# A change to a kernel

A Trainium2 kernel in Tile for eight cores. Each change is traced through the code before it is run; then its result is given, and at the end why.

## The inputs

From the reference program:

~~~python
kernel_name = 'mk_hybrid_d1_jaxref_r8_02353d'
~~~

The reference program's inputs, by name, type and shape, before any split over the cores:

~~~text
L0_attn_a_u: bfloat16 [16, 256, 128]
L0_attn_a_A_log: bfloat16 [64]
L0_attn_a_D: bfloat16 [128]
L0_attn_a_C_re: bfloat16 [128, 64]
L0_attn_a_C_im: bfloat16 [128, 64]
L0_attn_a_log_dt: bfloat16 [128]
L0_attn_b_W_attn: bfloat16 [768, 128]
L0_attn_b_W_proj: bfloat16 [128, 512]
L0_ffn_Wg: bfloat16 [128, 8]
L0_ffn_bg: bfloat16 [8]
L0_ffn_W1: bfloat16 [8, 128, 256]
L0_ffn_b1: bfloat16 [8, 256]
L0_ffn_W2: bfloat16 [8, 256, 128]
L0_ffn_b2: bfloat16 [8, 128]
~~~

## The kernel

This version passes the check below.

~~~python
import math
import ml_dtypes
import numpy as np
import concourse.bass as bass
import concourse.tile as tile
from concourse import mybir
BF = mybir.dt.bfloat16
F32 = mybir.dt.float32
U32 = mybir.dt.uint32
I32 = mybir.dt.int32
PEAK = 38.0
ACT = mybir.ActivationFunctionType
ALU = mybir.AluOpType
AX = mybir.AxisListType
PE = mybir.EngineType.PE
ENG = mybir.EngineType
bf16 = ml_dtypes.bfloat16
def input_shard_spec():
    return {"L0_attn_a_u": (("core_a", "core_b", "hbm"), None, None)}
def _tables():
    k = np.arange(256)[:, None].astype(np.float64)
    l = np.arange(256)[None, :].astype(np.float64)
    ang = (2 * k + 1) * (2 * l + 1) * np.pi / 1024
    sym = np.stack([np.cos(ang), np.sin(ang)], 0)
    cs = sym.transpose(1, 0, 2).reshape(128, 2, 2, 256)
    th = (2 * k + 1) * l * np.pi / 512
    fk = np.stack([np.cos(th), np.sin(th)], 0) / 256.0
    fk = fk.reshape(2, 128, 2, 256).transpose(3, 0, 2, 1)
    fk = fk.reshape(32, 8, 4, 128).transpose(0, 2, 1, 3).reshape(32, 8 * 512)
    fk = np.tile(fk[None], (4, 1, 1)).reshape(128, 8 * 512)
    p = np.arange(128)
    bm = (p[:, None] // 32 == np.arange(4)[None, :]).astype(np.float64)
    io8 = np.broadcast_to(np.arange(8.0)[None], (128, 8))
    hm = ((p[:, None] // 8) % 8 == np.arange(8)[None, :]).astype(np.float64)
    h16 = (p[:, None] // 8 == np.arange(16)[None, :]).astype(np.float64)
    low = (p[:, None] % 32 < 16).astype(np.float64)
    f32 = np.concatenate([bm, io8, hm, h16, low, 1 - low], 1).astype(np.float32)
    ident = np.eye(128)
    q = np.arange(64)
    triq = np.where(q[None, :] >= (p[:, None] % 64), 0.0, -30000.0)
    blk = (p[:, None] // 8 == p[None, :] // 8).astype(np.float64)
    low = (p % 32 < 16).astype(np.float64)
    px = (p[:, None] == p[None, :] + 16) * low[None, :]
    py = (p[:, None] == p[None, :] - 16) * (1 - low)[None, :]
    bfc = np.concatenate([ident, triq, px, py, blk], 1).astype(bf16)
    return cs.reshape(128, 1024).astype(bf16), fk.astype(bf16), f32, bfc
def kernel(tc: tile.TileContext, ins: dict, outs: list) -> None:
    nc = tc.nc
    out = outs[0]
    x_in = ins["L0_attn_a_u"]
    cs_np, fk_np, f32_np, bfc_np = _tables()
    cs_d = nc.inline_tensor(cs_np, name="cs_tab")
    fk_d = nc.inline_tensor(fk_np, name="fk_tab")
    f32_d = nc.inline_tensor(f32_np, name="f32_tab")
    bfc_d = nc.inline_tensor(bfc_np, name="bfc_tab")
    with tc.sbuf_pool(name="const", bufs=1) as cp, tc.sbuf_pool(name="work", bufs=1) as wp:
        alog = cp.tile([128, 1], BF, name="alog")
        for h, q in enumerate((nc.scalar, nc.gpsimd)):
            q.dma_start(alog[64 * h:64 * h + 64, :], ins["L0_attn_a_A_log"][:].unsqueeze(1))
        ldt = cp.tile([128, 128], BF, name="ldt")
        nc.sync.dma_start(ldt[:], ins["L0_attn_a_log_dt"][:].partition_broadcast(128))
        nc.scalar.preload_act_table_set("natural_log_exp_and_others")
        xx = cp.tile([128, 2, 2, 128], BF, name="xx")
        nc.sync.dma_start(xx[:].rearrange("p b c m -> p b (c m)"), x_in.rearrange("b (p c) m -> p b (c m)", c=2))
        x = [xx[:, b] for b in range(2)]
        cdup = cp.tile([128, 2, 64], BF, name="cdup")
        nc.scalar.dma_start(cdup[:], ins["L0_attn_a_C_re"][:, :].unsqueeze(1).to_broadcast([128, 2, 64]))
        bfc = cp.tile([128, 576], BF, name="bfc")
        nc.sync.dma_start(bfc[:], bfc_d[:, :])
        ident = bfc[:, 0:128]
        mz = bfc[:, 128:192]
        perm = (bfc[:, 192:320], bfc[:, 320:448])
        blk = bfc[:, 448:576]
        cs = cp.tile([128, 2, 2, 256], BF, name="cs")
        nc.scalar.dma_start(cs[:], cs_d[:, :].rearrange("p (l c k) -> p l c k", l=2, c=2))
        fk = cp.tile([128, 4, 8, 128], BF, name="fk")
        fkv = fk_d[:, :].rearrange("p (c b k) -> p c b k", b=8, c=4)
        nc.sync.dma_start(fk[:, 2:4], fkv[:, 2:4])
        f32c = cp.tile([128, 38], F32, name="f32c")
        nc.scalar.dma_start(f32c[:], f32_d[:, :])
        bm = f32c[:, 0:4]
        io8 = f32c[:, 4:12]
        hm = f32c[:, 12:20]
        h16 = f32c[:, 20:36]
        nc.sync.dma_start(fk[:, 0:2], fkv[:, 0:2])
        dbc = cp.tile([128, 128], BF, name="dbc")
        nc.sync.dma_start(dbc[:], ins["L0_attn_a_D"][:].partition_broadcast(128))
        wa = cp.tile([128, 6, 128], BF, name="wa")
        nc.sync.dma_start(wa[:], ins["L0_attn_b_W_attn"].rearrange("(s o) c -> o s c", o=128))
        wpr = cp.tile([128, 4, 128], BF, name="wpr")
        nc.sync.dma_start(wpr[:], ins["L0_attn_b_W_proj"].rearrange("c (s k) -> c s k", s=4))
        wgr = cp.tile([128, 8], BF, name="wgr")
        nc.sync.dma_start(wgr[:], ins["L0_ffn_Wg"][:, :])
        wgb = cp.tile([128, 8], BF, name="wgb")
        nc.sync.dma_start(wgb[:], ins["L0_ffn_Wg"][127, :].partition_broadcast(128))
        wg = cp.tile([128, 2, 8], BF, name="wg")
        nc.gpsimd.memset(wg[:, 1, :], 0.0)
        nc.sync.dma_start(wg[127:128, 0, :], ins["L0_ffn_bg"][:].unsqueeze(0))
        w1r = cp.tile([128, 8, 256], BF, name="w1r")
        nc.sync.dma_start(w1r[0:127], ins["L0_ffn_W1"][:, 0:127, :].rearrange("e d h -> d e h"))
        w1l = cp.tile([128, 8, 256], BF, name="w1l")
        nc.sync.dma_start(w1l[:], ins["L0_ffn_W1"][:, 127, :].partition_broadcast(128))
        w1 = cp.tile([128, 8, 256], BF, name="w1")
        nc.sync.dma_start(w1[127:128], ins["L0_ffn_b1"][:, :].unsqueeze(0))
        w2 = cp.tile([128, 16, 128], BF, name="w2")
        nc.sync.dma_start(w2[:], ins["L0_ffn_W2"].rearrange("e (c p) d -> p (e c) d", p=128))
        b2 = cp.tile([8, 128], BF, name="b2")
        nc.sync.dma_start(b2[:], ins["L0_ffn_b2"][:, :])
        jv = wp.tile([128, 40], F32, name="jv")
        nc.gpsimd.iota(jv[:, 0:32], [[-8, 32]], base=0, channel_multiplier=0, allow_small_or_imprecise_dtypes=True)
        nc.gpsimd.iota(jv[:, 32:40], [[-1, 8]], base=0, channel_multiplier=0, allow_small_or_imprecise_dtypes=True)
        eps = wp.tile([128, 1], F32, name="eps")
        nc.vector.memset(eps[:], 1e-5)
        warm = wp.tile([128, 512], BF, name="warm")
        nc.vector.memset(warm[:], 0.0)
        kd = wp.tile([128, 8, 4, 32], BF, name="kd")
        nc.vector.memset(kd[:, :, :, 16:32], 0.0)
        vmt = [wp.tile([128, 2, 544], BF, name="vm%d" % b) for b in range(2)]
        vzt = [wp.tile([128, 2, 544], BF, name="vz%d" % b) for b in range(2)]
        vm = [t_[:, :, 0:512].rearrange("p t (j x) -> p t j x", j=4) for t_ in vmt]
        vz = [t_[:, :, 0:512].rearrange("p t (j x) -> p t j x", j=4) for t_ in vzt]
        xnc = {n: wp.tile([128, 2, 128], BF, name=n + "xn") for n in ("m1a", "m1b", "m2a", "m2b")}
        def ln_bn(src, pfx):
            st = wp.tile([128, 2, 6], F32, name=pfx + "st")
            for t in range(2):
                nc.vector.bn_stats(st[:, t, :], src[:, t, :])
            return st
        def ln_aggr(st, pfx):
            mv = wp.tile([128, 2, 2], F32, name=pfx + "mv")
            for t in range(2):
                nc.vector.bn_aggr(mv[:, t, :], st[:, t, :])
            return mv
        def ln_stats(src, pfx):
            return ln_aggr(ln_bn(src, pfx), pfx)
        def ln_rstd(mv, pfx):
            rs = wp.tile([128, 2], F32, name=pfx + "rs")
            nc.scalar.activation(rs[:], mv[:, :, 1], ACT.Ln, bias=eps[:])
            nc.scalar.activation(rs[:], rs[:], ACT.Exp, scale=-0.5)
            return rs
        mhalf = wp.tile([128, 2], F32, name="mhalf")
        nc.vector.memset(mhalf[:], -0.5)
        def pool_rstd(mv, pfx):
            rs = wp.tile([128, 2], F32, name=pfx + "rs")
            nc.gpsimd.tensor_scalar(rs[:], mv[:, :, 1], 1e-5, None, ALU.add)
            nc.gpsimd.tensor_tensor(rs[:], rs[:], mhalf[:], ALU.pow)
            return rs
        def ln_apply(eng, src, dst, mv, rs, m=128):
            for t in range(2):
                r = eng.tensor_scalar(dst[:, t, 0:m], src[:, t, 0:m], mv[:, t, 0:1], rs[:, t:t + 1],
                                  ALU.subtract, ALU.mult)
            return r
        def layernorm(src, dst, pfx, m=128):
            mv = ln_stats(src, pfx)
            ln_apply(nc.vector, src, dst, mv, ln_rstd(mv, pfx), m)
        k1 = wp.tile([128, 4, 128], BF, name="k1")
        x1 = [wp.tile([128, 2, 128], F32, name="x1_%d" % b) for b in range(2)]
        wpz = wp.tile([128, 2, 4, 128], BF, name="wpz")
        wat = wp.tile([128, 6, 128], BF, name="wat")
        wpt = wp.tile([128, 4, 128], BF, name="wpt")
        with tc.psum_pool(name="ps_k", bufs=1) as pk, tc.manual_schedule(engines={PE, ENG.DVE, ENG.Activation, ENG.Pool}):
            kf = pk.tile([128, 4, 128], F32, name="kf")
            def heat(n):
                for _ in range(n):
                    nc.tensor.matmul(kf[:].rearrange("p a b -> p (a b)"), lhsT=warm[:, 0:128], rhs=warm[:],
                                     start=True, stop=True)
            heat(8)
            nega = wp.tile([128, 1], F32, name="nega")
            dtg = wp.tile([128, 16, 4], F32, name="dtg")
            for h in range(2):
                ps = slice(64 * h, 64 * h + 64)
                nc.scalar.activation(dtg[ps], ldt[ps, :].rearrange("p (mi g) -> p g mi", mi=4)[:, 16 * h:16 * h + 16, :],
                                     ACT.Exp)
            nc.scalar.activation(nega[:], alog[:], ACT.Exp)
            ar1 = wp.tile([128, 64, 32], F32, name="ar1")
            ar2 = wp.tile([128, 64, 8], F32, name="ar2")
            dtf = dtg[:].rearrange("p g m -> p (g m)").unsqueeze(2)
            e1 = wp.tile([128, 16, 128], BF, name="e1")
            e2 = wp.tile([128, 64, 8], BF, name="e2")
            e2c = wp.tile([128, 16, 4, 8], BF, name="e2c")
            u = wp.tile([128, 2, 2, 128], BF, name="u")
            def ar1_part(eng, q):
                s = slice(16 * q, 16 * q + 16)
                eng.tensor_tensor(ar1[:, s, :], dtf[:, s].to_broadcast([128, 16, 32]),
                                  jv[:, 0:32].unsqueeze(1).to_broadcast([128, 16, 32]), ALU.mult)
            def e1_part(q):
                nc.scalar.activation(e1[:].rearrange("p g x -> p (g x)")[:, 512 * q:512 * q + 512],
                                     ar1[:, 16 * q:16 * q + 16, :].rearrange("p s a -> p (s a)"), ACT.Exp, scale=nega[:])
            ar1_part(nc.vector, 0)
            nc.gpsimd.tensor_tensor(ar2[:], dtf.to_broadcast([128, 64, 8]),
                                    jv[:, 32:40].unsqueeze(1).to_broadcast([128, 64, 8]), ALU.mult)
            ar1_part(nc.gpsimd, 2)
            ar1_part(nc.gpsimd, 3)
            e1_part(0)
            ar1_part(nc.vector, 1)
            e1_part(1)
            nc.scalar.activation(e2[:], ar2[:], ACT.Exp, scale=nega[:])
            e1_part(2)
            e1_part(3)
            ct0 = pk.tile([128, 128], BF, name="tpw")
            nc.tensor.transpose(ct0[:], cdup[:].rearrange("p h n -> p (h n)"), ident)
            heat(8)
            cts = wp.tile([128, 16, 4], BF, name="cts")
            for h in range(2):
                ps = slice(64 * h, 64 * h + 64)
                nc.vector.tensor_copy(cts[ps], ct0[ps, :].rearrange("p (mi g) -> p g mi", mi=4)[:, 16 * h:16 * h + 16, :])
            mvs = [ln_stats(x[b], "l%d" % b) for b in range(2)]
            nc.vector.tensor_tensor(e2c[:].rearrange("p g m b -> p (g m) b"), e2[:],
                                    cts[:].rearrange("p g m -> p (g m)").unsqueeze(2).to_broadcast([128, 64, 8]), ALU.mult)
            rss = [pool_rstd(mvs[b], "l%d" % b) for b in range(2)]
            ln_apply(nc.vector, x[0], u[:, 0], mvs[0], rss[0])
            for tl in xnc.values():
                nc.gpsimd.memset(tl[:, :, 127:128], 1.0)
            for b in range(2):
                for tl in (vmt[b], vzt[b]):
                    nc.gpsimd.memset(tl[:], 0.0)
            ub = wp.tile([128, 2, 4, 128], BF, name="ub")
            def fwd(b):
                up = pk.tile([128, 4, 128], F32, name="up%d" % b)
                for c in range(4):
                    for lc in range(2):
                        nc.tensor.matmul(up[:, c], lhsT=cs[:, lc, c // 2, (c % 2)::2],
                                         rhs=u[:, b, lc, :], start=(lc == 0), stop=(lc == 1))
                nc.scalar.copy(ub[:, b], up[:])
            for h in range(2):
                ps = slice(64 * h, 64 * h + 64)
                kp = pk.tile([128, 16, 4, 8], F32, name="kp", bufs=2)
                for g in range(16):
                    nc.tensor.matmul(kp[:, g].rearrange("p m b -> p (m b)"), lhsT=e1[ps, g, :],
                                     rhs=e2c[ps, g].rearrange("p m b -> p (m b)"), start=True, stop=True)
                if h == 0:
                    nc.vector.tensor_tensor(kd[:, :, :, 0:16].rearrange("p b m g -> p g m b"), kp[:],
                                            bm.unsqueeze(1).unsqueeze(3).to_broadcast([128, 16, 4, 8]), ALU.mult)
                else:
                    for m in range(4):
                        ps = slice(32 * m, 32 * m + 32)
                        nc.scalar.copy(kd[ps, :, m, 16:32].rearrange("p b g -> p g b"), kp[ps, :, m, :])
            fwd(0)
            ln_apply(nc.vector, x[1], u[:, 1], mvs[1], rss[1])
            wgd = wp.tile([128, 8], F32, name="wgd")
            pa = [wp.tile([128, 4, 128], BF, name="pa%d" % b) for b in range(2)]
            pb = [wp.tile([128, 4, 128], BF, name="pb%d" % b) for b in range(2)]
            yy = [wp.tile([128, 4, 128], BF, name="yy%d" % b) for b in range(2)]
            dbw = wp.tile([128, 128], F32, name="dbw")
            nc.vector.tensor_scalar(dbw[:], dbc[:], 1.0 / 256, None, ALU.mult)
            kfc = [pk.tile([128, 128], F32, name="kp", bufs=2) for _ in range(2)]
            for c in (2, 3, 0, 1):
                dst = kf[:, c, :] if c > 1 else kfc[c][:]
                for b in range(8):
                    nc.tensor.matmul(dst, lhsT=fk[:, c, b, :], rhs=kd[:, b].rearrange("p m g -> p (m g)"),
                                     start=(b == 0), stop=(b == 7))
                if c == 3:
                    nc.scalar.copy(k1[:, 2:4, :], kf[:, 2:4, :])
                    fwd(1)
                    b = 0
                    nc.vector.tensor_tensor(pa[b][:, 2:4], ub[:, b, 2:4], k1[:, 2:4], ALU.mult)
                    nc.vector.tensor_tensor(pb[b][:, 0:2], ub[:, b, 0:2], k1[:, 2:4], ALU.mult)
                if c < 2:
                    nc.vector.tensor_tensor(k1[:, c, :], kfc[c][:], dbw[:], ALU.add)
            wps = pk.tile([128, 4, 128], F32, name="up0")
            wpv = wps[:].rearrange("p a b -> p (a b)").bitcast(BF)
            wps2 = pk.tile([128, 4, 128], BF, name="tpw")
            for s in range(6):
                nc.tensor.transpose(wpv[:, 128 * s:128 * s + 128], wa[:, s, :], ident)
            for s in range(4):
                nc.tensor.transpose(wps2[:, s, :], wpr[:, s, :], ident)
            heat(2)
            nc.scalar.copy(wat[:], wpv[:, 0:768].rearrange("p (s c) -> p s c", s=6))
            nc.scalar.copy(wpt[:], wps2[:])
            yps = []
            for b in range(2):
                yp = pk.tile([128, 2, 128], F32, name="yp%d" % b)
                yps.append(yp)
                nc.vector.tensor_tensor(pa[b][:, 0:2], ub[:, b, 0:2], k1[:, 0:2], ALU.mult)
                if b == 0:
                    nc.vector.tensor_tensor(yy[b][:, 0:2], pa[b][:, 0:2], pa[b][:, 2:4], ALU.subtract)
                nc.vector.tensor_tensor(pb[b][:, 2:4], ub[:, b, 2:4], k1[:, 0:2], ALU.mult)
                if b == 0:
                    nc.vector.tensor_tensor(yy[b][:, 2:4], pb[b][:, 0:2], pb[b][:, 2:4], ALU.add)
                if b:
                    heat(3)
                    nc.vector.tensor_tensor(pa[b][:, 2:4], ub[:, b, 2:4], k1[:, 2:4], ALU.mult)
                    nc.vector.tensor_tensor(x1[0][:], x[0], yps[0][:], ALU.add)
                    mva = ln_stats(x1[0], "m1a")
                    nc.vector.tensor_tensor(pb[b][:, 0:2], ub[:, b, 0:2], k1[:, 2:4], ALU.mult)
                    nc.vector.tensor_tensor(yy[b][:, 0:2], pa[b][:, 0:2], pa[b][:, 2:4], ALU.subtract)
                    nc.vector.tensor_tensor(yy[b][:, 2:4], pb[b][:, 0:2], pb[b][:, 2:4], ALU.add)
                for lc in range(2):
                    for c in range(4):
                        nc.tensor.matmul(yp[:, lc], lhsT=cs[:, c % 2, c // 2, lc::2], rhs=yy[b][:, c],
                                         start=(c == 0), stop=(c == 3))
            nc.gpsimd.tensor_tensor(wgd[0:127], wgr[0:127], wgb[0:127], ALU.subtract)
            nc.gpsimd.tensor_copy(wg[0:127, 0, :], wgd[0:127])
            nc.gpsimd.tensor_tensor(wg[0:127, 1, :], wgd[0:127], wg[0:127, 0, :], ALU.subtract)
            for e in range(0, 8, 2):
                nc.gpsimd.tensor_tensor(w1[0:127, e:e + 2], w1r[0:127, e:e + 2], w1l[0:127, e:e + 2], ALU.subtract)
            for i in range(2):
                nc.gpsimd.tensor_scalar(wpz[:, i], wpt[:], f32c[:, 36 + i:37 + i], None, ALU.mult)
            for b in range(2):
                for tl in (vmt[b][:, 0], vmt[b][:, 1]):
                    for lo in (16, 256):
                        nc.gpsimd.memset(tl[:, lo:lo + 272].rearrange("p (j y) -> p j y", j=2)[:, :, 0:128].rearrange(
                            "p j (c e) -> p j c e", c=4)[:, :, :, 0:8], 1.0)
                for z in range(2):
                    for lo in (16, 256):
                        nc.gpsimd.memset(vzt[b][64 * z:64 * z + 64, z, lo:lo + 272].rearrange("p (j y) -> p j y", j=2)
                                         [:, :, 0:128].rearrange("p j (c e) -> p j c e", c=4)[:, :, :, 0:8], 1.0)
            nc.vector.tensor_tensor(x1[1][:], x[1], yps[1][:], ALU.add)
        every = [wp.tile([128, 8, 256], BF, name="every%d" % b) for b in range(2)]
        mine = [wp.tile([128, 2, 128], BF, name="mine%d" % b) for b in range(2)]
        x2 = [wp.tile([128, 2, 128], F32, name="x2_%d" % b) for b in range(2)]
        x3 = [wp.tile([128, 2, 128], F32, name="x3_%d" % b) for b in range(2)]
        scale = 1.0 / math.sqrt(8.0)
        with tc.psum_pool(name="ps", bufs=1, reuse_waits="tile") as pp, tc.manual_schedule(engines={PE}):
            def bank(name, shape=(128, 512), dt=F32, tag="a"):
                return pp.tile(list(shape), dt, tag=tag, name=name, bufs=2 if tag == "a" else 1)
            def big(name, shape):
                return pp.tile(list(shape), F32, tag="st", name=name, bufs=2)
            def heat2(n):
                hb = big("heat", (128, 2, 512))
                for i in range(n):
                    nc.tensor.matmul(hb[:, i % 2], lhsT=warm[:, 0:128], rhs=warm[:], start=True, stop=True)
            def after(inst, prev):
                tc.add_manual_dep(inst.ins, prev.ins.name, mybir.DependencyInfo(
                    mybir.DependencyClass.NoSync, mybir.DependencyReason.DATA), reason="order")
            applied = {}
            tail = []
            def ln_transpose(src, pfx, bg, xn=None, mv=None, split=False, hot=0):
                m = 128 if xn is None else 127
                if xn is None:
                    xn = wp.tile([128, 2, 128], BF, name=pfx + "xn")
                mv = mv or ln_stats(src, pfx)
                rs = pool_rstd(mv, pfx) if bg or pfx == "at0" else ln_rstd(mv, pfx)
                if hot:
                    heat2(hot)
                if split:
                    yield
                if bg:
                    yield
                applied[pfx] = ln_apply(nc.vector, src, xn, mv, rs, m)
                if bg:
                    yield
                xt = wp.tile([128, 256], BF, name=pfx + "xt")
                tp = bank(pfx + "tp", (128, 2, 128), BF)
                for t in range(2):
                    nc.tensor.transpose(tp[:, t, :], xn[:, t, :], ident)
                if pfx in ("m1a", "m2b"):
                    heat2(2)
                dst = xt[:].rearrange("p (m t) -> p t m", t=2)
                if bg or pfx == "at0":
                    applied[pfx + "xt"] = nc.vector.tensor_copy(dst, tp[:])
                else:
                    nc.scalar.copy(dst, tp[:])
                yield
                return xt
            def moe(xs, xo, pfx, bg, alt=False):
                xt = yield from ln_transpose(xs, pfx, bg, xnc[pfx], mva if pfx == "m1a" else None,
                                            hot=4 if pfx == "m2b" else 0)
                hs, ts, ys = {}, {}, {}
                split = pfx == "m2b"
                sm = bank(pfx + "sm", (128, 2, 8), tag="a" if bg or alt else "v1")
                for t in range(2):
                    for c in range(2):
                        nc.tensor.matmul(sm[:, t, :], lhsT=xt[:, t::2], rhs=wg[:, c, :], start=(c == 0), stop=(c == 1))
                def hidden(g, half=None):
                    if half is None:
                        hp = big(pfx + "hp", (128, 2, 2, 256))
                        h = wp.tile([128, 2, 2, 256], BF, name="h", bufs=4)
                        for i in range(2):
                            for c in range(2):
                                nc.tensor.matmul(hp[:, i, c], lhsT=w1[:, 2 * g + i, c * 128:c * 128 + 128], rhs=xt[:],
                                                 start=True, stop=True)
                        if (pfx, g) == ("m1a", 0):
                            nc.scalar.activation(h[:, 0], hp[:, 0], ACT.Relu)
                            nc.vector.tensor_scalar(h[:, 1], hp[:, 1], 0.0, None, ALU.max)
                        elif alt:
                            for i in range(2):
                                nc.scalar.activation(h[:, i], hp[:, i], ACT.Relu)
                        else:
                            nc.scalar.activation(h[:], hp[:], ACT.Relu)
                        hs[g] = h
                        return
                    if not half:
                        hs[g] = wp.tile([128, 2, 2, 256], BF, name="h", bufs=4)
                    hp = bank(pfx + "hp", (128, 2, 256))
                    for c in range(2):
                        nc.tensor.matmul(hp[:, c], lhsT=w1[:, 2 * g + half, c * 128:c * 128 + 128], rhs=xt[:],
                                         start=True, stop=True)
                    if (bg and not tail) or (half and not bg):
                        nc.vector.tensor_scalar(hs[g][:, half], hp[:], 0.0, None, ALU.max)
                    else:
                        nc.scalar.activation(hs[g][:, half], hp[:], ACT.Relu)
                def scale_act(g):
                    tm = wp.tile([128, 4, 128], BF, name="tm", bufs=6)
                    y = ys.pop(g)
                    for i in range(2):
                        for t in range(2):
                            nc.scalar.activation(tm[:, 2 * i + t], y[:, i, t], ACT.Copy, scale=comb[:, 2 * g + i, t:t + 1])
                    ts[g] = tm
                def outp(g):
                    tag = "v%d" % (g - 2) if alt and g > 1 else "v1" if not alt and not bg and g == 3 else "a"
                    y = bank(pfx + "y", (128, 2, 2, 128), tag=tag)
                    h = hs.pop(g)
                    for i in range(2):
                        for t in range(2):
                            for c in range(2):
                                nc.tensor.matmul(y[:, i, t, :], lhsT=h[:, i, c, t::2],
                                                 rhs=w2[:, 4 * g + 2 * i + c, :], start=(c == 0), stop=(c == 1))
                    ys[g] = y
                def scale_y(g):
                    tm = wp.tile([128, 4, 128], BF, name="tm", bufs=6)
                    r = nc.vector.tensor_tensor(tm[:], ys.pop(g)[:].rearrange("p i t m -> p (i t) m"),
                                            comb[:, 2 * g:2 * g + 2, :].rearrange("p e t -> p (e t)").unsqueeze(2)
                                            .to_broadcast([128, 4, 128]), ALU.mult)
                    if bg and scaled:
                        after(r, scaled[0])
                    ts[g] = tm
                if split:
                    hidden(0, 0)
                    hidden(0, 1)
                m8 = wp.tile([128, 2, 8], F32, name=pfx + "m8")
                ix = wp.tile([128, 2, 8], U32, name=pfx + "ix")
                for t in range(2):
                    nc.vector.max(m8[:, t, :], sm[:, t, :])
                ed = wp.tile([128, 2], F32, name=pfx + "ed")
                nc.vector.tensor_tensor(ed[:], m8[:, :, 1], m8[:, :, 0], ALU.subtract)
                if not bg:
                    nc.scalar.activation(ed[:], ed[:], ACT.Exp)
                for t in range(2):
                    nc.vector.max_index(ix[:, t, :], m8[:, t, :], sm[:, t, :])
                ixf = wp.tile([128, 2, 2], F32, name=pfx + "ixf")
                nc.vector.tensor_copy(ixf[:], ix[:, :, 0:2])
                oh = wp.tile([128, 2, 2, 8], F32, name=pfx + "oh")
                nc.vector.tensor_tensor(oh[:].rearrange("p t i e -> p (t i) e"),
                                        io8.unsqueeze(1).to_broadcast([128, 4, 8]),
                                        ixf[:].rearrange("p t i -> p (t i)").unsqueeze(2).to_broadcast([128, 4, 8]),
                                        ALU.is_equal)
                if bg:
                    hidden(0, 0)
                    yield
                    hidden(0, 1)
                    yield
                    nc.scalar.activation(ed[:], ed[:], ACT.Exp)
                    hidden(1, 0)
                elif not split:
                    hidden(0)
                    yield
                    hidden(1)
                    yield
                else:
                    yield
                    hidden(1)
                    yield
                if alt:
                    hidden(2)
                    outp(0)
                    yield
                sp = wp.tile([128, 2], F32, name=pfx + "sp")
                nc.vector.tensor_scalar(sp[:], ed[:], 1.0, None, ALU.add)
                w01 = wp.tile([128, 2], F32, name=pfx + "w01")
                nc.vector.reciprocal(w01[:], sp[:])
                tw = wp.tile([128, 2, 8], F32, name=pfx + "tw")
                for t in range(2):
                    r = nc.vector.scalar_tensor_tensor(tw[:, t], oh[:, t, 1], ed[:, t:t + 1], oh[:, t, 0], ALU.mult, ALU.add)
                    if alt:
                        after(r, applied["at0xt"])
                comb = wp.tile([128, 8, 2], F32, name=pfx + "comb")
                nc.vector.tensor_tensor(comb[:].rearrange("p e t -> p t e"), tw[:],
                                        w01[:].unsqueeze(2).to_broadcast([128, 2, 8]), ALU.mult)
                cbb = wp.tile([128, 2, 8], BF, name=pfx + "cbb")
                nc.vector.tensor_copy(cbb[:], comb[:].rearrange("p e t -> p t e"))
                def comb_t():
                    ctp = bank(pfx + "ctp", (8, 2, 128), BF, tag="a" if bg or alt else "v1")
                    for t in range(2):
                        nc.tensor.transpose(ctp[:, t, :], cbb[:, t, :], ident)
                    cbt = wp.tile([8, 2, 128], BF, name=pfx + "cbt")
                    nc.vector.tensor_copy(cbt[:], ctp[:])
                    return cbt
                def acc_b2():
                    for t in range(2):
                        nc.tensor.matmul(acc[:, t], lhsT=cbt[:, t, :], rhs=b2[:], start=(t == 0), stop=False,
                                         skip_group_check=True)
                def pair(k, a, b):
                    if (a, b) == (0, 1):
                        r = wp.tile([128, 4, 128], BF, name="tm", bufs=6)
                        nc.gpsimd.tensor_tensor(r[:], ts[a][:], ts[b][:], ALU.add)
                        ts[k] = r
                def acc_g(g):
                    for i in range(2):
                        nc.tensor.matmul(acc[:].rearrange("p t m -> p (t m)"), lhsT=ident,
                                         rhs=ts[g][:, 2 * i:2 * i + 2].rearrange("p t m -> p (t m)"),
                                         start=False, stop=(g == 3 and i == 1), skip_group_check=True)
                if bg:
                    for g in range(3):
                        yield
                        outp(g)
                        scale_y(g)
                        if g == 1:
                            pair(0, 0, 1)
                        yield
                        hidden(g + 1, 1)
                        if g < 2:
                            yield
                            hidden(g + 2, 0)
                    cbt = comb_t()
                    yield
                    outp(3)
                    scale_y(3)
                    pair(2, 2, 3)
                    yield
                else:
                    if not alt:
                        hidden(2)
                        outp(0)
                    scale_y(0)
                    if not alt:
                        yield
                    hidden(3)
                    yield
                    cbt = comb_t()
                    outp(1)
                    scale_y(1)
                    if not alt:
                        outp(2)
                    yield
                    if alt:
                        outp(2)
                        scale_y(2)
                        pair(0, 0, 1)
                        yield
                        outp(3)
                        scale_y(3)
                        yield
                    acc = bank(pfx + "acc", (128, 2, 128), tag="a" if alt else "v0")
                    if not alt:
                        scale_act(2)
                        outp(3)
                        scale_y(3)
                    acc_b2()
                    acc_g(0)
                    yield
                    if not alt:
                        acc_g(1)
                    acc_g(2)
                    yield
                    acc_g(3)
                if bg:
                    acc = bank(pfx + "acc", (128, 2, 128))
                    acc_b2()
                    for g in (0, 2, 3):
                        acc_g(g)
                    yield
                r = nc.vector.tensor_tensor(xo[:], xs[:], acc[:], ALU.add)
                if bg:
                    after(r, applied["m2b"])
                yield
            xta = {}
            kbs = {}
            qt = {}
            kt = {}
            ctm = {}
            prepped = {}
            def diag(ap):
                return ap.rearrange("p (j y) -> p j y", j=4)[:, :, 0:128].rearrange(
                    "p j (c e) -> p j c e", c=4)[:, :, :, 0:8]
            def prep(b, bg):
                pfx = "at%d" % b
                xt = yield from ln_transpose(x2[b], pfx, bg, split=not bg)
                xta[b] = xt
                xz = wp.tile([128, 2, 64], BF, name="xz%d" % b)
                nc.gpsimd.tensor_copy(xz[:], xt[:].rearrange("p (c h m) -> p c h m", c=2, h=2)[:, :, 0, :])
                qt[b] = wp.tile([128, 4, 256], BF, name="qt%d" % b)
                kt[b] = wp.tile([128, 8, 256], BF, name="kt%d" % b)
                kb = kbs[b] = wp.tile([128, 256], BF, name="kb%d" % b)
                kp = bank("kps", (128, 256), tag="a" if bg else "v0")
                nc.tensor.matmul(kp[:], lhsT=wat[:, 4, :], rhs=xt[:], start=True, stop=True)
                def q_mm(sp):
                    qp = bank("qps", (128, 2, 256))
                    for s in range(2):
                        nc.tensor.matmul(qp[:, s], lhsT=wat[:, 2 * sp + s, :], rhs=xt[:], start=True, stop=True)
                    return qp
                if bg:
                    nc.vector.tensor_copy(kb[:], kp[:])
                    nc.vector.tensor_copy(qt[b][:, 0:2], q_mm(0)[:])
                    for i in (0, 4):
                        nc.vector.tensor_scalar(kt[b][:, i, :], kb[:], hm[:, i:i + 1], None, ALU.mult)
                    yield
                    nc.vector.tensor_copy(qt[b][:, 2:4], q_mm(1)[:])
                    yield
                else:
                    qps = [q_mm(sp) for sp in range(2)]
                    nc.scalar.copy(qt[b][:, 0:2], qps[0][:])
                    for i in (0, 4):
                        nc.vector.tensor_scalar(kt[b][:, i, :], kp[:], hm[:, i:i + 1], None, ALU.mult)
                    nc.scalar.copy(kb[:], kp[:])
                    yield
                    nc.vector.tensor_copy(qt[b][:, 2:4], qps[1][:])
                for i in (1, 5):
                    nc.vector.tensor_scalar(kt[b][:, i, :], kb[:], hm[:, i:i + 1], None, ALU.mult)
                yield
                vp = bank("vps", (128, 3, 128))
                for t in range(2):
                    nc.tensor.matmul(vp[:, t, :], lhsT=xt[:, 128 * t:128 * t + 128], rhs=wat[:, 5, :], start=True, stop=True)
                nc.tensor.matmul(vp[:, 2, :], lhsT=xz[:].rearrange("p c m -> p (c m)"), rhs=wat[:, 5, :], start=True, stop=True)
                def heads(ap):
                    return ap.rearrange("p (c j d) -> p j c d", c=4, j=4)
                for t in range(2):
                    nc.vector.tensor_copy(diag(vmt[b][:, t]), heads(vp[:, t]))
                for z in range(2):
                    ps = slice(64 * z, 64 * z + 64)
                    prepped[b] = nc.vector.tensor_copy(diag(vzt[b][ps, z]), heads(vp[ps, 2]))
                for i in (2, 6, 3, 7):
                    nc.gpsimd.tensor_tensor(kt[b][:, i, :], kb[:], hm[:, i:i + 1].to_broadcast([128, 256]), ALU.mult)
                ctm[b] = wp.tile([128, 2, 4, 256], BF, name="ctm%d" % b)
                yield
            mx = wp.tile([128, 2, 2], F32, name="mx")
            def guard(b):
                r = nc.vector.tensor_reduce(mx[:, b, 0:1], qt[b][:], AX.XY, ALU.max, apply_absolute_value=True)
                after(r, prepped[1])
                yield
                r = nc.vector.tensor_reduce(mx[:, b, 1:2], kbs[b][:], AX.X, ALU.max, apply_absolute_value=True)
                after(r, prepped[1])
                yield
            flag = wp.tile([1, 1], I32, name="flag")
            def verdict():
                bd = wp.tile([128, 2], BF, name="bd")
                nc.vector.tensor_tensor(bd[:], mx[:, :, 0], mx[:, :, 1], ALU.mult)
                yield
                bt = bank("bt", (1, 2, 128))
                for b in range(2):
                    nc.tensor.matmul(bt[:, b], lhsT=bd[:, b:b + 1], rhs=blk, start=True, stop=True)
                pk_ = wp.tile([1, 1], F32, name="pk_")
                nc.vector.tensor_reduce(pk_[:], bt[:].rearrange("p b n -> p (b n)"), AX.X, ALU.max)
                nc.vector.tensor_scalar(pk_[:], pk_[:], PEAK / scale, None, ALU.is_le)
                nc.vector.tensor_copy(flag[:], pk_[:])
                yield
            def exact_attention(pending):
                vt = [wp.tile([128, 2, 128], BF, name="vt%d" % b) for b in range(2)]
                ob = [wp.tile([128, 2, 512], BF, name="ob%d" % b) for b in range(2)]
                for b in range(2):
                    vp = bank("sv", (128, 2, 128))
                    for t in range(2):
                        nc.tensor.matmul(vp[:, t], lhsT=xta[b][:, 128 * t:128 * t + 128], rhs=wat[:, 5, :],
                                         start=True, stop=True)
                    nc.vector.tensor_copy(vt[b][:], vp[:])
                with tc.For_i(0, 16, 1) as h:
                    for b in range(2):
                        km = wp.tile([128, 256], BF, name="km", bufs=2)
                        nc.vector.tensor_scalar(km[:], kbs[b][:], h16[:, bass.ds(h, 1)], None, ALU.mult)
                        with tc.For_i(0, 4, 1) as g:
                            for t in range(2):
                                sp_ = bank("ss", (128, 256))
                                nc.tensor.matmul(sp_[:], lhsT=qt[b][:, bass.ds(g, 1), t::2].rearrange("p a q -> p (a q)"),
                                                 rhs=km[:], start=True, stop=True)
                                sm = wp.tile([128, 256], F32, name="ssm", bufs=2)
                                nc.vector.tensor_copy(sm[:], sp_[:])
                                nc.gpsimd.affine_select(sm[:], sm[:], [[-1, 256]], ALU.is_ge, -3.0e38, base=t,
                                                        channel_multiplier=2)
                                nm = wp.tile([128, 4], F32, name="snm", bufs=2)
                                nc.vector.tensor_reduce(nm[:, 0:1], sm[:], AX.X, ALU.max)
                                nc.vector.tensor_scalar(nm[:, 1:2], nm[:, 0:1], -scale, None, ALU.mult)
                                pe_ = wp.tile([128, 256], BF, name="spe", bufs=2)
                                nc.scalar.activation(pe_[:], sm[:], ACT.Exp, scale=scale, bias=nm[:, 1:2],
                                                     accum_out=nm[:, 2:3])
                                nc.vector.reciprocal(nm[:, 3:4], nm[:, 2:3])
                                tp = bank("stp", (128, 2, 128), BF)
                                for i in range(2):
                                    nc.tensor.transpose(tp[:, i], pe_[:, 128 * i:128 * i + 128], ident)
                                ptt = wp.tile([128, 2, 128], BF, name="sptt", bufs=2)
                                nc.vector.tensor_copy(ptt[:], tp[:])
                                po = bank("spo", (128, 8))
                                for i in range(2):
                                    nc.tensor.matmul(po[:], lhsT=ptt[:, i], rhs=vt[b][:, i, bass.ds(h * 8, 8)],
                                                     start=(i == 0), stop=(i == 1))
                                nc.vector.tensor_scalar(ob[b][:, t, bass.ds(g * 128 + h * 8, 8)], po[:], nm[:, 3:4], None,
                                                        ALU.mult)
                with tc.For_i(0, 4, 1) as g:
                    for b in range(2):
                        for t in range(2):
                            tp = bank("sot", (128, 128), BF)
                            nc.tensor.transpose(tp[:], ob[b][:, t, bass.ds(g * 128, 128)], ident)
                            ot = wp.tile([128, 128], BF, name="sot_", bufs=2)
                            nc.vector.tensor_copy(ot[:], tp[:])
                            pj = bank("spj", (128, 128))
                            nc.tensor.matmul(pj[:], lhsT=ot[:], rhs=wpt[:, bass.ds(g, 1), :].rearrange("p a c -> p (a c)"),
                                             start=True, stop=True)
                            nc.vector.tensor_tensor((x3, x2)[b][b][:, t], (x3, x2)[b][b][:, t], pj[:], ALU.add)
                nc.vector.memset(ctm[0][:], 0.0)
                nc.vector.memset(qt[1][:], 0.0)
                for t in range(2):
                    nc.vector.memset(diag(vmt[1][:, t]), 0.0)
                    nc.vector.memset(diag(vzt[1][:, t]), 0.0)
                for pt in pending:
                    nc.gpsimd.memset(pt[:], 1.0)
            oacc = {}
            def scores(b, sp, j, pi):
                q2 = qt[b][:, 2 * sp:2 * sp + 2, :]
                if True:
                    cr = [(ci, slice(64 * ci, 64 * ci + 64), dict(skip_group_check=True, tile_position=(64 * ci, 0)))
                          for ci in range(2)]
                    if j < 4:
                        st = big("st", (128, 2, 2, 256))
                        for ci, r, kw in cr:
                            nc.tensor.matmul(st[:, ci, :, 64:256], lhsT=kt[b][r, 4 * pi + j, 0:128],
                                             rhs=q2[r, :, 64:256], start=True, stop=True, **kw)
                        for ci, r, kw in cr:
                            nc.tensor.matmul(st[:, ci, :, 0:64], lhsT=kt[b][r, 4 * pi + j, 128:256],
                                             rhs=q2[r, :, 192:256], start=True, stop=True, **kw)
                        pt = wp.tile([128, 2, 2, 256], BF, name="pt", bufs=10)
                    else:
                        st = big("stz", (128, 2, 4, 2, 64))
                        for z in range(2):
                            for ci, r, kw in cr:
                                nc.tensor.matmul(st[64 * z:64 * z + 64, ci], lhsT=ident[r, r],
                                                 rhs=mz[r].unsqueeze(1).to_broadcast([64, 8, 64]), start=True, stop=False,
                                                 skip_group_check=True, tile_position=(64 * ci, 64 * z))
                        for jj in range(4):
                            for z in range(2):
                                for ci, r, kw in cr:
                                    nc.tensor.matmul(st[64 * z:64 * z + 64, ci, jj],
                                                     lhsT=kt[b][r, 4 * pi + jj, 128 * z:128 * z + 64],
                                                     rhs=q2[r, :, 128 * z:128 * z + 64], start=False, stop=(jj == 3),
                                                     skip_group_check=True, tile_position=(64 * ci, 64 * z))
                        pt = wp.tile([128, 2, 4, 2, 64], BF, name="pt", bufs=10)
                    sl = "p a b c -> p (a b c)" if j < 4 else "p a b c d -> p (a b c d)"
                    nc.scalar.activation(pt[:].rearrange(sl), st[:].rearrange(sl), ACT.Exp, scale=scale)
                    if j < 4:
                        pm = pt[:, :, :, 0:128].rearrange("p c s (h q) -> p (c s) h q", h=2)
                        nc.gpsimd.affine_select(pm, pm, [[0, 4], [0, 2], [1, 64]], ALU.is_ge, 0.0, base=64,
                                                channel_multiplier=-1)
                    return pt
            late = []
            def pvs(b, sp, j, pts):
                if j == 0:
                    oacc[b, sp] = [pp.tile([128, 2, 256], F32, name="v%d" % t) for t in range(2)]
                bk = oacc[b, sp]
                def mm(i, kk, c, q, rhs, start, stop):
                    o = slice(32 * c, 32 * c + 32)
                    nc.tensor.matmul(bk[i][o, :, q], lhsT=kk[:, o], rhs=rhs, start=start, stop=stop,
                                     skip_group_check=True, tile_position=(0, 32 * c))
                if j < 4:
                    for c in range(4):
                        mm(j // 2, vm[b][:, 0, j], c, slice(64, 256), pts[c % 2][:, c // 2, :, 64:256], j == 0, False)
                    for c in range(4):
                        mm(j // 2, vm[b][:, 1, j], c, slice(192, 256), pts[c % 2][:, c // 2, :, 0:64], False, j == 3)
                else:
                    for jj in range(4):
                        for z in range(2):
                            for c in range(4):
                                mm(jj // 2, vz[b][:, z, jj], c, slice(128 * z, 128 * z + 64), pts[c % 2][:, c // 2, jj],
                                   jj == 2 and z == 0, jj == 1 and z == 1)
                if j in (4, 3):
                    i = int(j == 3)
                    if i == 0:
                        late[:] = [wp.tile([128, 2, 256], BF, name="ob", bufs=4) for _ in range(2)]
                    ob = list(late)
                    end = (b, sp, i) == (1, 1, 1)
                    parts = ((0, 1), (1, 2)) if sp == 1 else ((0, 2),)
                    for lo, up in parts if end else ((0, 2),):
                        nc.vector.tensor_copy(ob[i][:, lo:up], bk[i][:, lo:up])
                    if i:
                        fin.append((b, sp, ob, parts))
                    if end:
                        tail.append(1)
                        run(bg2, 1)
                        finish()
            fin = []
            scaled = {}
            def finish():
                while fin:
                    b, sp, ob, parts = fin.pop()
                    if True:
                        sums = bank("sums", (128, 2, 256), tag="v0" if (b, sp) == (1, 1) else "a")
                        rc = wp.tile([128, 2, 256], F32, name="rc", bufs=2)
                        rb = wp.tile([128, 2, 256], BF, name="rb", bufs=2)
                        for k, lo, up in ((0, 0, 2),) + tuple((1,) + p for p in parts):
                            nc.tensor.matmul(sums[:, lo:up].rearrange("p s q -> p (s q)"), lhsT=perm[k],
                                             rhs=ob[k][:, lo:up].rearrange("p s q -> p (s q)"), start=(k == 0),
                                             stop=(k == 1), skip_group_check=True)
                        for lo, up in parts:
                            nc.scalar.activation(rc[:, lo:up], sums[:, lo:up], ACT.Ln)
                            nc.scalar.activation(rb[:, lo:up], rc[:, lo:up], ACT.Exp, scale=-1.0)
                            for k in range(2):
                                last = nc.vector.tensor_tensor(ctm[b][:, k, 2 * sp + lo:2 * sp + up], ob[k][:, lo:up], rb[:, lo:up],
                                                        ALU.mult)
                        if tail:
                            scaled[0] = last
            flight = []
            def attention(bs, lag):
                pend = []
                for b in bs:
                    for sp in range(2):
                        for j in (0, 1, 4, 2, 3):
                            p0 = scores(b, sp, j, 0)
                            if len(pend) >= lag:
                                pvs(*pend.pop(0))
                            yield None
                            pend.append((b, sp, j, (p0, scores(b, sp, j, 1))))
                            finish()
                            flight[:] = [pt for e in pend for pt in e[3]]
                            yield b, sp, j
                while pend:
                    pvs(*pend.pop(0))
            def proj(b, sp, step=True):
                op = bank("op", (128, 2, 128))
                n = 0
                for s in (2 * sp, 2 * sp + 1):
                    for t in range(2):
                        for k in range(2):
                            nc.tensor.matmul(op[:, t, :], lhsT=ctm[b][:, k, s, t::2], rhs=wpz[:, k, s, :],
                                             start=n == 0, stop=n > 3 and k == 1, skip_group_check=True)
                            n += 1
                    if s == 2 * sp and step:
                        yield
                nc.vector.tensor_tensor(x3[b][:], (x2, x3)[sp][b][:], op[:], ALU.add)
                yield
            def send(b):
                o = out.rearrange("(r b) (p c) m -> b p r (c m)", b=2, c=2)[b]
                cuts = (0, 128) if b == 0 else (0, 32, 64, 96, 128)
                parts = [slice(lo, up) for lo, up in zip(cuts, cuts[1:])]
                with tc.collective(replica_groups=[list(range(8))], shared_outs=[every[b][:]], sems=len(parts)) as cc:
                    for ps, sem in zip(parts, cc.sems):
                        cc.remote_dma_broadcast_einops(every[b][ps], mine[b][ps].rearrange("p t m -> p (t m)"),
                                                       remote_sem=sem, repeat="R p f -> S p R f")
                    for i, (ps, sem) in enumerate(zip(parts, cc.sems)):
                        cc.wait_inc(sem, 16, acquire=[every[b][ps]])
                        (nc.sync, nc.scalar)[i % 2].dma_start(o[ps], every[b][ps])
                yield
            def chain(*gs):
                for g in gs:
                    yield from g
            def run(g, n=10 ** 9):
                for _ in range(n):
                    try:
                        next(g)
                    except StopIteration:
                        return False
                return True
            def pause(n):
                for _ in range(n):
                    yield
            mA, mB = moe(x1[0], x2[0], "m1a", False), moe(x1[1], x2[1], "m1b", False, True)
            pA = prep(0, False)
            for g, n in ((mA, 3), (mB, 1), (mA, 6), (mB, 2),
                         (pA, 1), (mB, 1), (pA, 1), (mB, 1), (pA, 2)):
                with tc.high_priority(offset=400 if g is pA else 0):
                    run(g, n)
            done = []
            def mark(g):
                yield from g
                done.append(1)
            bg1 = chain(pA, mB, mark(prep(1, True)), guard(0), guard(1), verdict())
            bg2 = chain(pause(1), proj(0, 1), moe(x3[0], mine[0], "m2a", True), send(0))
            bg = bg1
            pp0 = [proj(b, 0) for b in range(2)]
            hz = bank("hz", (128, 512), tag="v1")
            for n, at in enumerate(attention((0, 1), 2)):
                if n == 1:
                    for _ in range(2):
                        nc.tensor.matmul(hz[:], lhsT=warm[:, 0:128], rhs=warm[:], start=True, stop=True)
                with tc.high_priority(offset=200):
                    run(bg, 1)
                    while at == (0, 1, 2) and not done:
                        run(bg1, 1)
                if at and at[1:] in ((1, 2), (1, 3)):
                    run(pp0[at[0]], 1)
                if at == (1, 0, 1):
                    run(bg1)
                    ok = nc.values_load(flag[0:1, 0:1], min_val=0, max_val=1)
                    with tc.If(ok == 0, preferred_fallthrough_block=False):
                        exact_attention(list(flight))
                    bg = bg2
            run(bg2, 1)
            heat2(2)
            run(proj(1, 1, False))
            run(bg2, 1)
            mB = moe(x3[1], mine[1], "m2b", False)
            run(mB, 1)
            run(bg2)
            run(chain(mB, send(1)))
~~~

## The check

Each version is built for the chip and then run in the instruction-level simulator with its race detector on. The run must end, and the outputs must be finite and agree with the reference within bounds. A version can fail by a data race, a semaphore race, a deadlock, NaN or inf, wrong values, a read of memory that it has not written, or a refusal by the build. The simulator fills memory that was never written with NaN and refuses most reads of bytes that still belong to an earlier tile. Tile gives a tile its slot at its first write; tiles of one tag take their slots in the order in which the code first writes them, while other ready work may be reordered; a deadlock over slots is found when the kernel is built.

## Change 1, to the kernel above

~~~diff
--- before.py
+++ after.py
@@ -587,13 +587,12 @@
                     nc.vector.tensor_copy(qt[b][:, 2:4], q_mm(1)[:])
                     yield
                 else:
-                    qps = [q_mm(sp) for sp in range(2)]
-                    nc.scalar.copy(qt[b][:, 0:2], qps[0][:])
+                    nc.scalar.copy(qt[b][:, 0:2], q_mm(0)[:])
                     for i in (0, 4):
                         nc.vector.tensor_scalar(kt[b][:, i, :], kp[:], hm[:, i:i + 1], None, ALU.mult)
                     nc.scalar.copy(kb[:], kp[:])
                     yield
-                    nc.vector.tensor_copy(qt[b][:, 2:4], qps[1][:])
+                    nc.vector.tensor_copy(qt[b][:, 2:4], q_mm(1)[:])
                 for i in (1, 5):
                     nc.vector.tensor_scalar(kt[b][:, i, :], kb[:], hm[:, i:i + 1], None, ALU.mult)
                 yield
@@ -841,14 +840,14 @@
             mA, mB = moe(x1[0], x2[0], "m1a", False), moe(x1[1], x2[1], "m1b", False, True)
             pA = prep(0, False)
             for g, n in ((mA, 3), (mB, 1), (mA, 6), (mB, 2),
-                         (pA, 1), (mB, 1), (pA, 1), (mB, 1), (pA, 2)):
+                         (pA, 1), (mB, 1), (pA, 1), (mB, 1), (pA, 1)):
                 with tc.high_priority(offset=400 if g is pA else 0):
                     run(g, n)
             done = []
             def mark(g):
                 yield from g
                 done.append(1)
-            bg1 = chain(pA, mB, mark(prep(1, True)), guard(0), guard(1), verdict())
+            bg1 = chain(pA, pause(1), mB, mark(prep(1, True)), guard(0), guard(1), verdict())
             bg2 = chain(pause(1), proj(0, 1), moe(x3[0], mine[0], "m2a", True), send(0))
             bg = bg1
             pp0 = [proj(b, 0) for b in range(2)]
~~~

### Trace

1. Hunks in order.
   - `prep`, non-bg branch: the list `qps` goes. `q_mm(0)` feeds the ScalarE copy into `qt[0][:, 0:2]`, and `q_mm(1)` moves past a `yield` to feed the VectorE copy into `qt[0][:, 2:4]`. PSUM tag "a" (2 slots), tile shape (128, 2, 256).
   - Prologue list: the last entry is `(pA, 1)`, not `(pA, 2)`.
   - `bg1`: `pause(1)` stands between `pA` and `mB`.

2. `q_mm` first. Each call writes an F32 tile of 2*256*4 = 2048 bytes, one bank, with two matmuls from `wat[:, 2*sp+s]` and `xt`, and one copy reads it whole. Does the delayed `q_mm(1)` read anything gone? `xt` and `wat` have one slot each and stay live for later readers. Each bank has its single reader directly after it. One fewer "a" tile is pending at a time, so this hunk closes.

3. `pA` yields. P1 comes from `if split: yield`, P2 at the end of `ln_transpose`, P3 after `nc.scalar.copy(kb[:], kp[:])`, P4 after the `(1, 5)` loop, and P5 after `ctm[b] = ...`. The prologue gives 1+1+1 = 3 steps, so it stops at P3 instead of P4.

4. Attention calls, with n counted by `enumerate`. `scores(0,0,0,0)` comes before n=0, `scores(0,0,0,1)` before n=1, `scores(0,0,1,*)` before n=2 and n=3, and `scores(0,0,4,*)` before n=4 and n=5. With the change, n=0 runs `pA` to P4 and n=1 runs it to P5.

5. Is any `kt` row read before it is written? j=0 reads rows 0 and 4, written before P3. `q2` is `qt[0][:, 0:2]`, also before P3. j=1 reads rows 1 and 5, written at n=0, and its first read lies between n=1 and n=2. j=4 reads rows 0..3, then 4..7; rows 2, 6, 3, 7 are written at n=1. `vm[0]` and `vz[0]` are filled at n=1, before the first `pvs`. Every read has its writer earlier in the code.

6. Yields of `mB` (`alt=True`): Y1 `ln_transpose`; Y2 `hidden(0)`; Y3 `hidden(1)`; Y4 `hidden(2)`, `outp(0)`; Y5 `scale_y(0)`, `hidden(3)`; Y6 `outp(1)`; Y7 `outp(2)`; Y8 `outp(3)`; Y9 to Y11 the accumulation and `x2`. The prologue runs 1+2+1+1 = 5 steps, to Y5, in both versions.

7. Which tags follow? `tag = "v%d" % (g - 2) if alt and g > 1` gives `outp(2)` tag "v0" and `outp(3)` tag "v1". `bank` gives these one slot. `oacc[b, sp]` takes `pp.tile(..., name="v%d" % t)`; the default tag is the name and the pool has `bufs=1`, so it is the same slot.

8. When does `oacc` open? `if len(pend) >= lag` with lag 2: `pend` has 0 entries at j=0 and 1 at j=1. At j=4 it has 2, so `pvs(0,0,0)` is called after n=3 and before the `yield None` that is n=4. Its `mm(j // 2, ...)` with j=0 writes tile "v0".

9. Before the change: n=0 reaches P5, n=1 reaches Y6, n=2 reaches Y7 ("v0"), n=3 reaches Y8 ("v1"). Both `y` tiles have been written and read by `scale_y` before `pvs(0,0,0)`. The passing order just fits.

10. After the change: n=0 P4, n=1 P5, n=2 the yield of `pause(1)`, n=3 Y6, n=4 Y7. So `outp(2)` writes its "v0" tile after `pvs(0,0,0)` has taken the slot for `oacc[0,0][0]`.

11. Can that slot be freed first? `oacc[0,0][0]` still gets matmuls from `pvs(0,0,1)` (before n=6) and `pvs(0,0,4)` (before n=8), and its reader `nc.vector.tensor_copy(ob[i][:, lo:up], bk[i][:, lo:up])` with i=0 comes in the j=4 call. All are later in the code than n=4. Its release depends on every accessor.

12. Could the scheduler move those matmuls ahead of `outp(2)`? `tc.manual_schedule(engines={PE})` keeps TensorE in code order, and `high_priority` does not lift that. `outp(2)` waits for the slot, the slot waits for the copy, and the copy waits for matmuls behind `outp(2)`. The cycle is closed.

13. "v1" for `outp(3)` at n=5: `oacc[0,0][1]` is first written in `pvs(0,0,4)` at jj=2, before n=8, so that tag is in order. `hz` at n=1 is also ahead of it. The catch-up at `(0, 1, 2)` finishes `prep(1)` in either version. Neither adds a fault.

14. Weighing: the operands are legal and all data is written before it is read. The one fault is the single "v0" slot, requested by `outp(2)` of `mB` in the middle of an open `oacc` group, on every schedule. The forecast is a deadlock over slots, found when the kernel is built.

Verdict before the run: it deadlocks (chance of passing: 4 in 100).

### Result

The version deadlocked.

~~~text
concourse.bass_interp.DeadlockException: Deadlock detected!
Tile m1by_808 (needed by I-809, InstMatmult from kernel.py::406) is waiting for a slot of tag 'v0' of pool 'ps' (bufs=1); all of that tag's slots are held by v0_798.
If the tiles on a line above must be live at the same time, raise bufs= for their tag or give some of them another tag.
Core 0, ins I-810, InstMatmult from kernel.py::406 deadlocked waiting for instruction I-809, InstMatmult from kernel.py::406 to start in instruction I-810
Core 0, ins I-811, InstMatmult from kernel.py::406 deadlocked waiting for instruction I-810, InstMatmult from kernel.py::406 to start in instruction I-811
Core 0, ins I-815, InstMatmult from kernel.py::406 deadlocked waiting for instruction I-814, InstMatmult from kernels/tile_own_1
~~~

## Trying a fix

Step 10 of the trace, with 11 and 12, found this: tile m1by_808 is the "v0" tile of outp(2), first needed by matmul I-809, and v0_798 is the open oacc[0,0][0]. The shorter prologue uses the one spare step; pause(1) spends another, so that entry goes.

~~~diff
--- before.py
+++ after.py
@@ -848,5 +848,5 @@
                 yield from g
                 done.append(1)
-            bg1 = chain(pA, pause(1), mB, mark(prep(1, True)), guard(0), guard(1), verdict())
+            bg1 = chain(pA, mB, mark(prep(1, True)), guard(0), guard(1), verdict())
             bg2 = chain(pause(1), proj(0, 1), moe(x3[0], mine[0], "m2a", True), send(0))
             bg = bg1
~~~

Now n=0 and n=1 finish pA, n=2 reaches Y6 and n=3 reaches Y7, so outp(2) and scale_y(2) precede pvs(0,0,0), which comes between n=3 and n=4. outp(3) falls at n=4, before "v1" opens ahead of n=8. The accumulation ends at n=7 and prep(1) at n=14, before its scores at n=20. The remaining risk is an "a" tile held across shifted steps; bt moves to n=20, after op is read at n=19. Chance of passing: 92 in 100.

The patched version passed the check.

The run confirms that dropping `pause(1)` cures the slot deadlock with `outp(2)` written at n=3; it was not run on a chip. It keeps the delayed `q_mm(1)` and the shorter prologue, tested only together, and gives up the pause between `pA` and `mB`. By the count, restoring `(pA, 2)` and keeping the pause would also put `outp(2)` at n=3; that was not run.

## Why change 1 failed

The rule that decides the case is stated under the check: tiles of one tag are first written in the order in which the code writes them. The order of the TensorE work comes from `tc.manual_schedule(engines={PE})`, and the conflict over the slot from the message.

Before the change, `outp(2)` and its reader `scale_y(2)` stood at n=2, ahead of `pvs(0,0,0)`, so the one slot was free in time.

On a chip. The build stops while the instructions are being ordered, so no program exists and nothing reaches a chip.

The trace in hindsight. Steps 10 to 12 decided it: `outp(2)` at n=4, behind `pvs(0,0,0)`, with TensorE in code order.

Step 9 overstates in "The passing order just fits": `outp(2)` stands at n=2 and may stand as late as n=3, so one step was spare and the change spent two. The patched version, which passes with `outp(2)` at n=3, confirms the margin.

It also bears out step 2, since it keeps the delayed `q_mm(1)`, and step 5, since P4 still runs at n=0 and P5 at n=1, as in the failing version. Step 13 names no second fault, and the patched run shows none at its own counts; the failing build stopped at the "v0" conflict. One sentence in step 13 is wrong: the catch-up at `(0, 1, 2)`, which is n=17, finishes nothing. `prep(1)` has yielded for the last time by n=13 before the change and by n=15 after it, so `done` is filled one step later, at n=14 or n=16, and the `while` loop runs no step.

To carry over. When a change removes or adds steps of interleaved generators, recount the step at which each tile of a shared single-slot PSUM tag is first written against the call that opens the other holder, with the fixed TensorE order in mind.
